# A change to a kernel

A Trainium2 kernel in raw Bass. Each change is traced through the code before it is run; then its result is given, and at the end why.

## The inputs

The reference program's inputs, by name, type and shape:

~~~text
x: float32 [4, 512, 512]
ctx_2048: float32 [4, 1601, 512]
L0_attn_Wi: float32 [512, 512]
L0_attn_Wf: float32 [512, 512]
L0_attn_Wg: float32 [512, 512]
L0_attn_Wo: float32 [512, 512]
L0_attn_gnorm_w: float32 [512]
L0_xattn_Wq: float32 [512, 512]
L0_xattn_Wk: float32 [512, 512]
L0_xattn_Wv: float32 [512, 512]
L0_ffn_w_ln1: float32 [512]
L0_ffn_wq: float32 [512, 512]
L0_ffn_bq: float32 [512]
L0_ffn_wk: float32 [512, 512]
L0_ffn_bk: float32 [512]
L0_ffn_wv: float32 [512, 512]
L0_ffn_bv: float32 [512]
L0_ffn_wo: float32 [512, 512]
L0_ffn_w_ln2: float32 [512]
L0_ffn_w_router: float32 [512, 8]
L0_ffn_w_gate_e: float32 [8, 512, 352]
L0_ffn_w_up_e: float32 [8, 512, 352]
L0_ffn_w_down_e: float32 [8, 352, 512]
L0_ffn_w_sh_gate: float32 [512, 1408]
L0_ffn_w_sh_up: float32 [512, 1408]
L0_ffn_w_sh_down: float32 [1408, 512]
L0_ffn_w_sh_eg: float32 [512, 1]
~~~

## The kernel

This version passes the check below. Parts that the changes do not touch are left out, as marked.

~~~python
import math
from contextlib import ExitStack
import numpy as np
import concourse.bass as bass
from concourse import mybir
F32 = mybir.dt.float32
F32R = mybir.dt.float32r
BF16 = mybir.dt.bfloat16
ALU = mybir.AluOpType
ACT = mybir.ActivationFunctionType
AX_X = mybir.AxisListType.X
P = 128
B, T, H = 4, 512, 512
KC = H // P
TT = T // P
N = 512
XH, XD = 32, 16
CTX = 1601
CT = -(-CTX // P)
# ... lines 20 to 25 left out
NEXP, MI, SI = 8, 352, 1408
IT = [(0, 128), (128, 128), (256, 96)]
# ... lines 28 to 30 left out
UNIT_BUFS = 4
# ... lines 32 to 34 left out
    def done(self, ins):
        ins.then_inc(self.sem, 1)
        self.n += 1
    def wait(self):
        self.eng.wait_ge(self.sem, self.base + self.n)
def apart(eng, sem, value, s_apart):
    eng.wait_ge(sem, value)
    eng.sem_inc(s_apart, 1)
def one(ap):
    return ap.rearrange("p o n -> p (o n)")
PASSED = []
class Memory:
    def __init__(self, nc, stack, tag=""):
        self.nc, self.stack, self.tag, self.sems = nc, stack, tag, []
        stack.callback(self.clear)
    def sb(self, name, shape, dt=F32):
        return self.stack.enter_context(self.nc.sbuf_tensor(self.tag + name, shape, dt))
    def banks(self):
        psum = self.stack.enter_context(self.nc.psum_tensor(self.tag + "psum", [P, 8, N], F32))
        return psum, [psum[:, i, :] for i in range(8)]
    def sem(self, *names):
        got = [self.nc.alloc_semaphore(self.tag + n) for n in names]
        self.sems += got
        return got if len(got) > 1 else got[0]
    def clear(self):
        PASSED.extend(self.sems)
    def clear_passed(self):
        if PASSED:
            self.nc.clear_and_free_semaphores(list(PASSED))
            PASSED.clear()
# ... lines 65 to 69 left out
    def tile(self, name, at, *shape, dt=F32):
        assert at % 8 == 0 and at + math.prod(shape) <= self.columns
        return self.nc.alloc_sbuf_tensor_at(f"{self.name}_{name}", [P, *shape], dt, offset=self.offset + 4 * at)[:]
def identities(nc, ident, ident16):
    with ExitStack() as stack:
        s_id = Memory(nc, stack).sem("identity")
        block = stack.enter_context(nc.Block())
# ... lines 77 to 83 left out
def product3(pe, out, lhs_hi, lhs_lo, rhs_hi, rhs_lo, chunks, first=True, last=True):
    terms = [(a, b) for c in range(chunks) for a, b in ((lhs_hi, rhs_hi), (lhs_hi, rhs_lo), (lhs_lo, rhs_hi))]
    for i, (a, b) in enumerate(terms):
        c = i // 3
        mm = pe.matmul(out, a(c), b(c), start=first and i == 0, stop=last and i == len(terms) - 1)
    return mm
# ... lines 90 to 96 left out
class CrossStart:
    LOADED, SPLIT, MEANS, ROOTS = 4, 2, 3, 2
    def __init__(self, E):
        U = KC * H
# ... lines 101 to 107 left out
class LayerNorm:
    STEPS = 3 * TT
    def __init__(self, dve, X, row, tiles, own, s_ve, s_rstd, s_apart, b):
        self.dve, self.X, self.row, self.own, self.b = dve, X, row, own, b
        self.stats, self.mv, self.ve, self.rstd = tiles
        self.s_ve, self.s_rstd, self.s_apart = s_ve, s_rstd, s_apart
    def tile(self, t):
        return one(self.X[:, bass.ds(self.row(t), 1), :])
# ... lines 116 to 139 left out
def hgrn(nc, X, ident, d):
    with ExitStack() as stack:
        m = Memory(nc, stack, "r_")
        U = KC * H
# ... lines 144 to 169 left out
        _, bank = m.banks()
        gate_bank = lambda n, g: bank[(3 * n + g) % 5]
        y_bank, ss_bank = bank[5:7], bank[7]
# ... lines 173 to 178 left out
        s_whi, s_wlo, s_x, s_xhi, s_xlo = m.sem("whi", "wlo", "x", "xhi", "xlo")
# ... lines 180 to 193 left out
        place = lambda n, g: 2 * g + n if n < 2 else 3 * n + g
# ... lines 195 to 197 left out
        def _(sp):
# ... lines 199 to 201 left out
            for i, t in PIECES[2:]:
# ... lines 203 to 206 left out
                if (i, t) == (2, 3):
                    sp.wait_ge(s_xlo0, KC)
                    sp.dma_start(x_raw[:], d["xT"][:, T:2 * T].rearrange("(k p) n -> p k n", p=P)).then_inc(s_x, 16)
# ... lines 210 to 214 left out
            for b in range(1, B):
                if b > 1:
                    sp.wait_ge(s_xlo, b - 1)
                    sp.dma_start(x_raw[:], d["xT"][:, b * T:(b + 1) * T].rearrange("(k p) n -> p k n", p=P)).then_inc(s_x, 16)
# ... lines 219 to 266 left out
        def _(act):
# ... lines 268 to 283 left out
            def split_x(b):
                act.wait_ge(s_x, b * 16)
# ... lines 286 to 288 left out
            def sigmoids(n, js):
                for j in js:
                    g, s = ((0, 1.0), (1, 1.0), (1, -1.0), (2, 1.0))[j]
                    act.wait_ge(s_gate, place(n, g) + 1)
# ... lines 293 to 341 left out
        def _(dve):
# ... lines 343 to 364 left out
            def gated(n):
                q, t = n % 2, n % KC
                dve.wait_ge(s_sig, n * 4 + 1)
                dve.tensor_tensor(v[:], gate_bank(n, 0), sig[:, q, 0, :], ALU.mult).then_inc(s_v, 1)
                dve.wait_ge(s_v, n + 1)
                dve.wait_ge(s_sig, n * 4 + 3)
                own.done(dve.tensor_tensor(v[:], v[:], sig[:, q, 2, :], ALU.mult))
                own.wait()
                if n == B * KC - 1:
                    low_queries(1)
                if n >= 2:
                    dve.wait_ge(s_acc, n - 1)
                dve.tensor_tensor_scan(o[:, q, :], sig[:, q, 1, :], v[:], 0.0, ALU.mult, ALU.add).then_inc(s_o, 1)
                dve.wait_ge(s_sig, n * 4 + 4)
                dve.tensor_tensor(sg[:], gate_bank(n, 2), sig[:, q, 3, :], ALU.mult).then_inc(s_free, 1)
                dve.wait_ge(s_o, n + 1)
                dve.wait_ge(s_free, n + 1)
                if n == 0:
                    dve.wait_ge(s_gw, 16)
                if n >= 2:
                    dve.wait_ge(s_ohi, n - 1)
                dve.scalar_tensor_tensor(og[:, q, :], o[:, q, :], gw[:, t:t + 1], sg[:], ALU.mult, ALU.mult).then_inc(s_og, 1)
# ... lines 387 to 457 left out
        def _(pe):
# ... lines 459 to 482 left out
            def project(b):
# ... lines 484 to 488 left out
                for t in range(TT):
                    last = pe.matmul(ss_bank[:, t:t + 1], sumsq[:, 1, t * P:(t + 1) * P], ones[:], start=t == 0, stop=True, skip_group_check=True)
# ... lines 491 to 541 left out
class Timeline:
# ... lines 543 to 602 left out
    def softmax(self):
# ... lines 604 to 621 left out
        done, line_up = 0, self.QT + self.KU
# ... lines 623 to 677 left out
        for h in range(1, 2 * B):
            last = put_at["T", self.unit_of("KV", h * CT + CT - 1)]
# ... lines 680 to 683 left out
def cross_attention(nc, X, regions, first, begun, ident, d):
# ... lines 685 to 698 left out
    with ExitStack() as stack:
        m = Memory(nc, stack, "c_")
        R, S, A, Q = regions
        sw_hi, sw_lo, h_hi, h_lo, qk_hi, qk_lo = first
        N = Region(nc, m, "N", 2 * UNIT_BUFS * XH)
# ... lines 704 to 741 left out
        psum, bank = m.banks()
# ... lines 743 to 748 left out
        s_put, s_x, s_t, s_q, s_k, s_v = m.sem("put", "x", "t", "q", "k", "v")
# ... lines 750 to 768 left out
        def _(sp):
            def store_keys(piece):
                _, h, first, tiles = line.parts(piece.i)
# ... lines 772 to 830 left out
                    if (piece.kind, piece.i) == ("T", line.unit_of("KV", tile)):
# ... lines 832 to 950 left out
        def _(dve):
# ... lines 952 to 977 left out
            def take(piece, early, units):
# ... lines 979 to 1005 left out
                if piece.kind == "T":
# ... lines 1007 to 1022 left out
                    dve.tensor_tensor(lo, chunks, hi, ALU.subtract).then_inc(s_t, 1)
                if piece.kind == "O":
# ... lines 1025 to 1028 left out
                    dve.tensor_tensor(on, src[:].rearrange("p (q e) -> p q e", e=32)[:, :, 0:XD],
                                      rec[:].unsqueeze(2).to_broadcast([P, TT * HG, XD]), ALU.mult).then_inc(s_o, 1)
# ... lines 1031 to 1034 left out
                if piece.kind == "H":
# ... lines 1036 to 1038 left out
                    dve.scalar_tensor_tensor(h_lo[:, i, :], src[:], w1[:, i:i + 1], h_hi[:, i, :], ALU.mult, ALU.subtract).then_inc(s_hlo, 1)
# ... lines 1040 to 1065 left out
            def self_attention_ahead(j):
# ... lines 1067 to 1073 left out
                if 4 <= j < 7:
                    dve.wait_ge(s_shi, j - 3)
                    dve.tensor_tensor(sw_lo[j - 4], staged[j - 4], sw_hi[j - 4], ALU.subtract).then_inc(s_slo, 1)
# ... lines 1077 to 1080 left out
            dve.sem_inc(s_x, TT)
            dve.sem_inc(s_q, TT)
            dve.sem_inc(s_ms, begun.MEANS)
            dve.sem_inc(s_clo, begun.SPLIT)
            dve.sem_inc(s_wlo, 1)
# ... lines 1086 to 1124 left out
        def _(pe):
            def emptied(piece):
# ... lines 1127 to 1134 left out
                else:
                    pe.wait_ge({"X": s_x, "Q": s_q, "T": s_t, "O": s_o}[piece.kind], piece.nth)
            def put(piece):
# ... lines 1138 to 1142 left out
                if piece.kind == "X":
                    if i >= (B - 1) * TT:
                        pe.wait_ge(s_norm, LayerNorm.STEPS)
                    for c in range(KC):
                        mm = pe.transpose(dst[:, c * P:(c + 1) * P], X[:, i, c * P:(c + 1) * P], ident[:])
                if piece.kind in ("Q", "KV"):
                    buf = line.job_of(piece.kind, i) % 2
                    lhs = (lambda c: c_hi[:, buf, c, :], lambda c: c_lo[:, buf, c, :])
                    if piece.kind == "Q":
                        pe.wait_ge(s_x, i + 1)
# ... lines 1153 to 1213 left out
            pe.sem_inc(s_put, TT)
# ... lines 1215 to 1228 left out
            keep_busy(pe, bank[0], ident, 10)
WR, LG = 72, 16
def first_step(regions):
    R, S, _, Q = regions
# ... lines 1233 to 1237 left out
def experts_input(regions):
    R, _, A, _ = regions
    hi = [R.tile(f"g_hi{b}", 2 * b * KC * T, KC, T, dt=F32R) for b in range(B - 1)] + [A.tile("g_hi", 0, KC, T, dt=F32R)]
    lo = [R.tile(f"g_lo{b}", (2 * b + 1) * KC * T, KC, T, dt=F32R) for b in range(B - 1)] + [A.tile("g_lo", KC * T, KC, T, dt=F32R)]
    return hi, lo
def experts_start(regions):
    S = regions[1]
    at = 2 * KC * MI
    wr = S.tile("wr", at, KC, WR)
    wr_hi, wr_lo = (S.tile(f"wr{i}", at + i * KC * WR, KC, WR, dt=F32R) for i in (1, 2))
    at += 3 * KC * WR
    return S.tile("up_raw", 0, 2, KC, MI), wr, wr_hi, wr_lo, S.tile("logit", at, B * TT, NEXP + 1), S.tile("w2", at + B * TT * (NEXP + 1), KC)
class Item:
# ... lines 1251 to 1256 stand in the diff
TOPS = (1, 3, 4)
BESIDE = T - P
VALUES = (0, 1, 3, 2)
GATED = {(14, 0): ((0, 0), (0, 1)), (14, 1): ((0, 2), (0, 3)), (15, 0): ((1, 1), (1, 2))}
class Steps:
    N = B * KC
    def __init__(self):
        self.items, self.counts, self.spare, self.user = [], {}, 0, {}
# ... lines 1265 to 1267 left out
        for n in range(self.N):
# ... lines 1269 to 1271 left out
            for r in range(NR):
# ... lines 1273 to 1278 left out
                if r < 2 and n + 2 < self.N:
# ... lines 1280 to 1305 left out
        self.last = [self.item("O", B - 1, t) for t in range(TT)]
# ... lines 1307 to 1312 left out
    def item(self, kind, n, i):
        nth = self.counts[kind] = self.counts.get(kind, 0) + 1
        if kind == "G" and n >= B - 2:
            bank = i
        elif kind == "R" and n == B - 1:
            bank = HEADS_AT_ONCE
        else:
            bank = 6 + self.spare % 2
# ... lines 1321 to 1326 left out
def self_attention(nc, X, regions, first, ahead, hx, slots, ident, ident16, d):
# ... lines 1328 to 1331 left out
    STEPS = line.N
    widths = (T, T, T - ROUNDS[2][0] * P)
    with ExitStack() as stack:
        m = Memory(nc, stack, "s_")
        R, S, A, Q = regions
        w_hi, w_lo, h_hi, h_lo, qk_hi, qk_lo = first
        U = Region(nc, m, "U", 8 * KC * MI)
        up_hi, up_lo = (U.tile(f"s_up{i}", i * 4 * KC * MI, 2, 2, KC, MI, dt=F32R) for i in range(2))
# ... lines 1340 to 1343 left out
        (g_hi, g_lo), (up_raw, wr, wr_hi, wr_lo, logit, w2) = ahead
# ... lines 1345 to 1357 left out
        a = U.tile("s_a", AREA + FULL, T)
# ... lines 1359 to 1368 left out
        psum, bank = m.banks()
# ... lines 1370 to 1376 left out
        s_xd, s_uphi, s_uplo = m.sem("xd", "uphi", "uplo")
# ... lines 1378 to 1380 left out
        s_rec, s_a, s_ahi, s_alo, s_taken, s_x1, s_x = m.sem("rec", "a", "ahi", "alo", "taken", "x1", "x")
# ... lines 1382 to 1390 left out
        def _(sp):
# ... lines 1392 to 1397 left out
            for b in range(B):
                if b == 2:
# ... lines 1400 to 1404 left out
                    sp.wait_ge(s_put, line.find("A", STEPS - 1, 1).index + 1)
# ... lines 1406 to 1421 left out
        def _(pool):
# ... lines 1423 to 1445 left out
            for n in range(2, STEPS):
# ... lines 1447 to 1454 left out
                for i in range(2):
                    pool.wait_ge(s_hi, 2 * (n - 2) + i + 1)
                    pool.tensor_tensor(qk_lo[:, n % 2, i], rot[:, i], qk_hi[:, n % 2, i], ALU.subtract).then_inc(s_lo, 1)
# ... lines 1458 to 1465 left out
        def _(act):
            def squares(kind, b, ts):
                u = line.root(kind, b)
                for t in ts:
# ... lines 1470 to 1473 left out
                    if (kind, b) == ("H", B - 1):
                        act.wait_ge(s_norm, LayerNorm.STEPS)
# ... lines 1476 to 1488 left out
            def take(item):
# ... lines 1490 to 1492 left out
                if copied(item):
                    if item.nth > 2:
                        act.wait_ge(s_x, item.nth - 2)
# ... lines 1496 to 1575 left out
        def _(dve):
# ... lines 1577 to 1628 left out
            def maximum(n, r):
# ... lines 1630 to 1634 left out
                for at, t in zip((0, BESIDE), MAXIMA[r]):
                    dve.reduce_max(topx[:, t // 2, t % 2, ::SD], psum[:, 0:HPC, at:at + (t + 1) * P], AX_X).then_inc(s_top, 1)
            def low_output(n):
                dve.wait_ge(s_ahi, n + 1)
                dve.scalar_tensor_tensor(a_lo[:, n % RING, :], a[:], bv[:, n % KC:n % KC + 1], a_hi[:, n % RING, :], ALU.add, ALU.subtract).then_inc(s_alo, 1)
# ... lines 1640 to 1647 left out
            dve.tensor_tensor(w_lo[3], wo_raw, w_hi[3], ALU.subtract).then_inc(s_wlo, 1)
            dve.wait_ge(s_wlo, 1)
            dve.memset(ones, 1.0).then_inc(s_ones, 1)
            for n in range(STEPS):
                b, c = divmod(n, KC)
                if n == STEPS - 2:
                    dve.wait_ge(s_wrhi, 1)
                    dve.tensor_tensor(wr_lo, wr, wr_hi, ALU.subtract).then_inc(s_wr, 1)
# ... lines 1656 to 1692 left out
                if n < STEPS - 1:
                    dve.reciprocal(a[:], sum_bank).then_inc(s_rec, 1)
                    dve.wait_ge(s_rec, n + 1)
                    dve.tensor_tensor(a[:], o_bank, a[:], ALU.mult).then_inc(s_a, 1)
                for item in behind:
                    take(item)
            def last_low(t):
                ts = slice(t * P, (t + 1) * P)
                dve.wait_ge(s_ahi, STEPS + t)
                out = a_lo[:, (STEPS - 1) % RING, ts]
                dve.scalar_tensor_tensor(out, a[:, ts], bv[:, KC - 1:KC], a_hi[:, (STEPS - 1) % RING, ts], ALU.add, ALU.subtract).then_inc(s_alo, 1)
            for t in range(TT):
                ts = slice(t * P, (t + 1) * P)
                dve.reciprocal(a[:, ts], sum_bank[:, ts]).then_inc(s_rec, 1)
                dve.wait_ge(s_rec, STEPS + t)
                dve.tensor_tensor(a[:, ts], o_bank[:, ts], a[:, ts], ALU.mult).then_inc(s_a, 1)
# ... lines 1709 to 1711 left out
            def low_weights(j):
                dve.wait_ge(s_uphi, j + 1)
                dve.tensor_tensor(up_lo[:, 0, j, :, 0:CHUNKS[0] * P], up_raw[:, j, :, 0:CHUNKS[0] * P], up_hi[:, 0, j, :, 0:CHUNKS[0] * P], ALU.subtract).then_inc(s_uplo, 1)
            for item in line.last[0:1] + line.ahead[0:2] + line.last[1:2] + line.ahead[2:4] + line.last[2:3]:
                take(item)
            dve.wait_ge(s_lo, 2 * (STEPS - 2))
            dve.wait_ge(s_st, STEPS * NR)
# ... lines 1719 to 1730 left out
        def _(pe):
            rows = [slice(SD * j, SD * j + SD) for j in range(HPC)]
            def put(item, part=None):
# ... lines 1734 to 1739 left out
                k0, chunks = {None: (0, KC), 0: (0, KC - 1), 1: (KC - 1, 1)}[part]
# ... lines 1741 to 1786 left out
            def maxima(n, r):
                p, ts = n % 2, MAXIMA[r]
                first, wide = ts[0] * P, len(ts)
# ... lines 1790 to 1812 left out
            def weighted(n, r):
                c, b = n % KC, n // KC
                pe.wait_ge(s_ex, n * NR + r + 1)
                if r == 0 and n:
                    pe.wait_ge(s_a, n)
# ... lines 1818 to 1838 left out
            for n in range(STEPS):
                more = n + 1 < STEPS
                for r in range(NR):
# ... lines 1842 to 1858 left out
                    weighted(n, r)
                    if parted:
                        put(parted, 1)
                    for item in late:
# ... lines 1863 to 1870 stand in the diff
                if t < 2:
                    pe.wait_ge(s_xs, line.root("O", B - 1) * TT + t + 1)
                else:
                    pe.wait_ge(s_xd, t - 1)
                for item in line.behind:
# ... lines 1876 to 1881 stand in the diff
TW = 256
PAIRS, SINGLES = 16, 7
HALVES = 2 * PAIRS + SINGLES
NTILES = PAIRS + SINGLES
SLOTS = HALVES * P
def order_of_tiles():
    out, pair = [], 0
    for single in range(SINGLES):
        upto = (single + 1) * PAIRS // SINGLES
        out += [*range(pair, upto), PAIRS + single]
        pair = upto
# ... lines 1893 to 1919 left out
def moe(nc, X, regions, ahead, begun, hx, slots, ident, d, out):
    NR = NEXP + 1
    NI = len(IT)
    NTILE = B * TT
    UNITS = len(CHUNKS)
    passes = schedule()
    NP = len(passes)
    stages = passes[-1].stage + 1
    first = [next(x.p for x in passes if x.stage == w) for w in range(stages)]
# ... lines 1929 to 1935 left out
    parts = lambda w: NI if routed(w) else CHUNKS[unit_of(w)]
# ... lines 1937 to 1940 left out
    with ExitStack() as stack:
        m = Memory(nc, stack, "m_")
        R, S, A, Q = regions
        (h_hi, h_lo), (up_raw, _, _, _, logit, w2) = ahead
        dn_raw, dn_lo = Q.tile("m_dn_raw", 0, NI, H), Q.tile("m_dn_lo", NI * H, NI, H, dt=F32R)
# ... lines 1946 to 1951 stand in the diff
        ring = [dn_raw[:, NI - 1], spare]
        RINGS = len(ring)
        U = Region(nc, m, "U", 8 * KC * MI)
        offset, up_hi, up_lo = begun
        assert U.offset == offset
        sig, act_f = work[:, 0], work[:, 1]
        half = m.sb("half", [P, TT])
        prob = m.sb("prob", [P, NTILE, NEXP])
# ... lines 1960 to 1966 stand in the diff
        few_f = equal_f[:, 2 * NTILES * NEXP:2 * NTILES * NEXP + NEXP * NTILE]
        mask = m.sb("mask", [P, NEXP, NTILE], BF16)
        lower = m.sb("lower", [P, P], BF16)
        ones = m.sb("ones", [P, P], BF16)
# ... lines 1971 to 1974 left out
        at_s += NTILE * NEXP * NEXP // 2
        upto, place = (S.tile(f"m_place{i}", at_s + i * NEXP * NTILE, NEXP * NTILE) for i in range(2))
        at_s += 2 * NEXP * NTILE
        slot_f, chosen = (S.tile(f"m_slot{i}", at_s + i * 2 * NTILE, 2, NTILE) for i in range(2))
        at_s += 4 * NTILE
        mv, ve = S.tile("m_mv", at_s, TT, 2), S.tile("m_ve", at_s + 2 * TT, TT)
        at_s = 2 * KC * T - 2 * NEXP * NTILE
        restart = S.tile("m_restart", at_s, NEXP * NTILE)
        rank = S.tile("m_rank", at_s + NEXP * NTILE, NTILE, NEXP)
        np_e, ns_e, pairs_e, singles_e, pair_at, turn_e, single_at, shift, below = (restart[:, i * NEXP:(i + 1) * NEXP] for i in range(9))
        picked = m.sb("picked", [P, NTILE, NEXP])
        expert = m.sb("expert", [P, NTILES])
        slot = m.sb("slot", [P, 2, NTILE], mybir.dt.int32)
# ... lines 1988 to 1990 left out
        shared_w = m.sb("shared_w", [P, NTILE])
        stats = m.sb("stats", [P, TT, 6])
        rstd = m.sb("rstd", [P, TT])
        shift_n = restart[:, 9 * NEXP:9 * NEXP + TT]
        t_hi, t_lo = ([R.tile(f"m_t{i}{j}", (4 * i + j) * KC * TW, KC, TW, dt=F32R) for i in range(2)] for j in range(2))
        hs = R.tile("m_hs", 2 * KC * TW, 2, TW // P, H)
        ys = R.tile("m_ys", 6 * KC * TW, 2 * TW // P, H)
        cg = hs.rearrange("p a s n -> p (a s) n")
# ... lines 1999 to 2006 stand in the diff
        s_mask, s_pre, s_slot, s_soft = m.sem("mask", "pre", "slot", "soft")
        s_ring, s_scat = m.sem(*[f"ring{i}" for i in range(RINGS)]), m.sem(*[f"scat{i}" for i in range(RINGS)])
        s_up, s_uphi, s_uplo = m.sem("gate_in", "up_in"), m.sem("gate_hi", "up_hi"), m.sem("gate_lo", "up_lo")
# ... lines 2010 to 2012 left out
        s_gu, s_sig, s_t1, s_a, s_ahi, s_alo, s_y, s_x = m.sem("gu", "sig", "t1", "a", "ahi", "alo", "y", "x")
# ... lines 2014 to 2016 left out
        s_shift, s_last, s_scaled = m.sem("shift", "last", "scaled")
        s_ve, s_rstd, s_fin, s_out, s_own2 = m.sem("ve", "rstd", "fin", "out", "own2")
        m.clear_passed()
        block = stack.enter_context(nc.Block())
        @block.sync
        def _(sp):
            def load_half(w, j):
                unit = unit_of(w)
                if w:
                    sp.wait_ge(s_uplo[j], w)
# ... lines 2027 to 2034 left out
            def load_rows(tile):
                if 3 <= tile < NTILES and passes[R0 + tile - 3].turned:
                    sp.wait_ge(s_up_picked[1], 16 * tile)
                if tile == 0:
                    sp.wait_ge(s_gu, 2 * base(R0 - 1))
                    for i in range(RINGS):
                        sp.wait_ge(s_scat[i], 16 * 2 * len(range(i, NTILE, RINGS)))
                elif tile == 1:
                    sp.wait_ge(s_gu, 2 * base(R0 - 1))
# ... lines 2044 to 2082 left out
        def _(pool):
# ... lines 2084 to 2087 left out
            pool.memset(restart[:], 1.0).then_inc(s_const, 1)
# ... lines 2089 to 2097 left out
            pool.memset(restart[:].rearrange("p (e t) -> p e t", e=NEXP)[:, :, 0:1], 0.0).then_inc(s_const, 1)
# ... lines 2099 to 2111 left out
            def pick_up(tile):
                for j in range(2):
                    pool.wait_ge(s_uplo[j], UNITS + tile)
                    pool.indirect_dma_start(up_raw[:, j].rearrange("p k n -> p (k n)"), None, d["up"],
                                            bass.IndirectOffsetOnAxis(up_row[:, j, ORDER[tile]:ORDER[tile] + 1], 0)).then_inc(s_up_picked[j], 16)
            def pick_down(tile):
                pool.wait_ge(s_dnlo, UNITS + tile)
                if tile == 0:
                    for i in range(RINGS):
                        pool.wait_ge(s_scat[i], 16 * 2 * len(range(i, NTILE, RINGS)))
# ... lines 2122 to 2146 left out
        def _(act):
            def split_up(w, j):
# ... lines 2149 to 2152 left out
                if w >= 2:
                    act.wait_ge(s_gu, 2 * base(first[w - 1]))
                act.activation(up_hi[:, w % 2, j, :, 0:cols(w)], up_raw[:, j, :, 0:cols(w)], ACT.Copy).then_inc(s_uphi[j], 1)
            def split_down(w):
                if routed(w):
                    act.wait_ge(s_dn_picked, 16 * (w - UNITS + 1))
                else:
                    act.wait_ge(s_dn, 16 * (w + 1 if w < UNITS else w - NTILES + 1))
                if w:
                    act.wait_ge(s_y, ysub(first[w]))
                act.activation(dn_hi[:, 0:parts(w)], dn_raw[:, 0:parts(w)], ACT.Copy).then_inc(s_dnhi, 1)
            def high_rows(tile):
                if tile >= 2:
                    act.wait_ge(s_gu, 2 * base(R0 + tile - 1))
                if tile == 0:
                    act.wait_ge(s_gu, 2 * base(R0 - 1))
                if tile == 1:
                    act.wait_ge(s_gu, 2 * base(R0))
# ... lines 2171 to 2175 left out
            for j in range(2):
                act.sem_inc(s_uphi[j], 1)
            act.wait_ge(s_mid, 1)
            act.activation(prob[:], prob[:], ACT.Exp).then_inc(s_ex, 1)
            act.activation(shared_w[:].unsqueeze(2), logit[:, :, NEXP:NEXP + 1], ACT.Sigmoid).then_inc(s_sg, 1)
            split_down(0)
            for x in passes:
# ... lines 2183 to 2185 left out
                def sigmoid(i):
                    n, rows = base(p) + i, x.chunks[i][1]
                    act.wait_ge(s_gu, 2 * n + 1)
                    if n:
                        act.wait_ge(s_t1, n)
                    act.activation(sig[0:rows, 0:width], gu_bank[n % 2][0][0:rows, 0:width], ACT.Sigmoid).then_inc(s_sig, 1)
                def high_act(i):
                    n, rows = base(p) + i, x.chunks[i][1]
                    act.wait_ge(s_a, n + 1)
                    if p >= 2:
                        act.wait_ge(s_y, ysub(p - 1))
                    act.activation(a_hi[0:rows, p % 2, i, 0:width], act_f[0:rows, 0:width], ACT.Copy).then_inc(s_ahi, 1)
                def high_turned():
                    act.wait_ge(s_turned, turned_before(p) + 1)
                    act.wait_ge(s_y, ysub(p - 1))
                    act.activation(a_hi[:, p % 2, :, 0:P], gu_bank[base(p) % 2][0][:, 0:NI * P].rearrange("p (i n) -> p i n", i=NI), ACT.Copy).then_inc(s_ahi, 1)
                def results():
                    for s in range(prev.subs):
# ... lines 2204 to 2207 left out
                        act.activation(ys[:, n % NY], y_bank[s], ACT.Copy).then_inc(s_ye, 1)
                fresh = first[w] == p and w + 1 < stages
                single = len(x.chunks) == 1
# ... lines 2211 to 2255 left out
        def _(dve):
            def split_up(w, j):
                dve.wait_ge(s_uphi[j], w + 1)
                dve.tensor_tensor(up_lo[:, w % 2, j, :, 0:cols(w)], up_raw[:, j, :, 0:cols(w)], up_hi[:, w % 2, j, :, 0:cols(w)], ALU.subtract).then_inc(s_uplo[j], 1)
            def split_down(w):
                dve.wait_ge(s_dnhi, w + 1)
                dve.tensor_tensor(dn_lo[:, 0:parts(w)], dn_raw[:, 0:parts(w)], dn_hi[:, 0:parts(w)], ALU.subtract).then_inc(s_dnlo, 1)
            for j in range(2):
                dve.sem_inc(s_uplo[j], 1)
            def gated(x, i, half=None):
                n, rows, width = base(x.p) + i, x.chunks[i][1], x.across
                if half != 1:
                    dve.wait_ge(s_sig, n + 1)
                    if n:
                        dve.wait_ge(s_alo, n)
                        dve.wait_ge(s_ahi, n)
                    dve.tensor_tensor(act_f[0:rows, 0:width], gu_bank[n % 2][0][0:rows, 0:width], sig[0:rows, 0:width], ALU.mult).then_inc(s_t1, 1)
                if half == 0:
                    return
                dve.wait_ge(s_t1, n + 1)
                dve.wait_ge(s_gu, n * 2 + 2)
                dve.tensor_tensor(act_f[0:rows, 0:width], act_f[0:rows, 0:width], gu_bank[n % 2][1][0:rows, 0:width], ALU.mult).then_inc(s_a, 1)
            def low_act(x, i):
                n, rows, width = base(x.p) + i, x.chunks[i][1], x.width
                dve.wait_ge(s_ahi, n + 1)
                dve.tensor_tensor(a_lo[0:rows, x.p % 2, i, 0:width], act_f[0:rows, 0:width], a_hi[0:rows, x.p % 2, i, 0:width], ALU.subtract).then_inc(s_alo, 1)
            def low_turned(x):
                n = base(x.p)
                dve.wait_ge(s_ahi, n + 1)
                dve.tensor_tensor(a_lo[:, x.p % 2, :, 0:P], gu_bank[n % 2][0][:, 0:NI * P].rearrange("p (i n) -> p i n", i=NI),
                                  a_hi[:, x.p % 2, :, 0:P], ALU.subtract).then_inc(s_alo, 1)
# ... lines 2287 to 2289 left out
            dve.tensor_tensor(prob[:], logit[:, :, 0:NEXP], small[:].unsqueeze(2).to_broadcast([P, NTILE, NEXP]), ALU.subtract).then_inc(s_mid, 1)
# ... lines 2291 to 2294 left out
            own.wait()
            own.done(dve.tensor_tensor(prob[:], prob[:], small[:].unsqueeze(2).to_broadcast([P, NTILE, NEXP]), ALU.mult))
            own.wait()
            shape = [P, NTILE, NEXP, NEXP]
# ... lines 2299 to 2331 stand in the diff
                    own.wait()
                    own.done(dve.tensor_reduce(chosen[:, r, :], picked[:], AX_X, ALU.add))
                    own.wait()
            def places():
                each = lambda ap: ap.unsqueeze(2).to_broadcast([P, NEXP, NTILE])
                per_tile = lambda ap: ap.unsqueeze(1).to_broadcast([P, NTILES, NEXP])
                halves = count_f[:].unsqueeze(2).to_broadcast([P, NTILES, NEXP])
                placed = by_expert(place[:])
                behind = few_f
                own.done(dve.tensor_scalar(below, ranks_f[:, 0:NEXP], -float(NEXP), None, ALU.add))
                own.done(dve.tensor_reduce(np_e, few[:, :, 1::2], AX_X, ALU.add))
                own.done(dve.tensor_reduce(ns_e, few[:, :, 0::2], AX_X, ALU.add))
                own.wait()
                own.done(dve.tensor_tensor(ns_e, ns_e, np_e, ALU.subtract))
# ... lines 2346 to 2348 left out
                own.done(dve.tensor_tensor(pair_at, pairs_e, np_e, ALU.subtract))
                own.wait()
                pairs = pairs_e[:, NEXP - 1:NEXP]
                own.done(dve.scalar_tensor_tensor(turn_e, singles_e, pairs, ns_e, ALU.add, ALU.subtract))
                own.wait()
                own.done(dve.tensor_scalar(single_at, turn_e, float(PAIRS), pairs, ALU.min, ALU.max))
# ... lines 2355 to 2398 left out
            def shared_down(x, only=None):
                for t in range(TT) if only is None else (only,):
                    q = x.group * TT + t
                    dve.wait_ge(s_y, ysub(x.p) + t + 1)
                    if t == 0 and x.p > S2:
                        dve.wait_ge(s_cmb, 2 * min(NTILE, (x.p - S2) * MIX))
                    dve.scalar_tensor_tensor(X[:, q, :], y_bank[t], shared_w[:, q:q + 1], X[:, q, :], ALU.mult, ALU.add).then_inc(s_x, 1)
            def low_rows(tile):
                width = passes[R0 + tile].width
                for k in range(KC):
                    dve.wait_ge(s_thi, KC * tile + k // 2 * 2 + 2)
                    dve.scalar_tensor_tensor(t_lo[tile % 2][:, k, 0:width], t_bank[k // 2][:, (k % 2) * TW:(k % 2) * TW + width], w2[:, k:k + 1],
                                             t_hi[tile % 2][:, k, 0:width], ALU.mult, ALU.subtract).then_inc(s_tlo, 1)
            def combine(p, q):
                for r in range(2):
# ... lines 2414 to 2417 left out
                    else:
                        dve.wait_ge(s_x, xsub(p))
                    dve.scalar_tensor_tensor(X[:, q, :], cg[:, c % NY], chosen[:, r, q:q + 1], X[:, q, :], ALU.mult, ALU.add).then_inc(s_cmb, 1)
            for x in passes:
# ... lines 2422 to 2424 left out
                single = len(x.chunks) == 1
# ... lines 2426 to 2435 left out
                if p:
                    gated(x, 0)
                if p and single:
                    low_act(x, 0)
                if fresh:
                    split_up(w + 1, 0)
                if p and not single:
                    low_act(x, 0)
# ... lines 2444 to 2448 left out
                if 0 <= late < NTILE:
                    combine(p, late)
                if p in (S2 + 5, S2 + 7, NP - 1):
                    dve.wait_ge(s_cmb, 2 * min(NTILE, late + 1))
                    if p == NP - 1:
                        dve.wait_ge(s_x, xsub(p))
                    done = norm(2 if p == NP - 1 else (p - S2 - 5) // 2, 0)
                    for t in range(TT):
                        done.statistics(t)
                    done.variances()
                if first[w] == p and w and x.shared:
# ... lines 2460 to 2470 stand in the diff
                    for t in range(TT):
                        dve.sem_inc(s_fin, 1)
                if p == NP - 1:
                    shifts(3)
                if 0 <= late + 1 < NTILE:
                    combine(p, late + 1)
# ... lines 2477 to 2485 stand in the diff
                shared_down(passes[NP - 1], t)
                dve.wait_ge(s_x, xsub(NP - 1) + t + 1)
                final.statistics(t)
            final.variances()
# ... lines 2490 to 2492 left out
        def _(pe):
            def turn(tile):
                if tile < 2:
                    pe.wait_ge(s_x, xsub(R0 - 1 + tile))
# ... lines 2497 to 2505 left out
            def turn_act(n):
                pe.wait_ge(s_a, n + 1)
                for i in range(NI):
                    mm = pe.transpose(gu_bank[n % 2][0][:, i * P:(i + 1) * P], act_f[:, i * P:(i + 1) * P], ident[:])
                mm.then_inc(s_turned, 1)
            def down(x):
                p = x.p
                prev = passes[p - 1] if p else None
                pe.wait_ge(s_alo, base(p + 1))
                pe.wait_ge(s_dnlo, x.stage + 1)
# ... lines 2516 to 2525 stand in the diff
                    for i, (r0, rows) in enumerate(x.inner):
                        for a, w in ((a_hi, dn_hi), (a_hi, dn_lo), (a_lo, dn_hi)):
# ... lines 2528 to 2533 stand in the diff
                    hi, lo = h_hi[x.group], h_lo[x.group]
                else:
                    hi, lo = t_hi[x.tile % 2], t_lo[x.tile % 2]
                    pe.wait_ge(s_tlo, KC * (x.tile + 1))
                for j in range(2):
                    if p:
                        pe.wait_ge(s_uplo[j], w + 1)
                if x.turned:
                    n = base(p)
                    pe.wait_ge(s_a, n - 1)
                    for j in range(2):
                        product3(pe, gu_bank[n % 2][j][:, 0:MI], lambda c: hi[:, c, 0:P], lambda c: lo[:, c, 0:P],
                                 lambda c: up_hi[:, w % 2, j, c, :], lambda c: up_lo[:, w % 2, j, c, :], KC).then_inc(s_gu, 1)
# ... lines 2547 to 2550 left out
                    continue
                for i, (r0, rows) in enumerate(x.chunks):
                    n = base(p) + i
                    if n >= 2:
                        pe.wait_ge(s_a, n - 1)
                        if n - 2 in turned_chunks:
                            pe.wait_ge(s_alo, n - 1)
                    for j in range(2):
                        if n == 0:
                            pe.wait_ge(s_uplo[j], 1)
                        if i == 0 and j == 1 and p and passes[p - 1].turned:
# ... lines 2562 to 2576 stand in the diff
            pe.wait_ge(s_dnlo, x.stage + 1)
            for i, (r0, rows) in enumerate(x.chunks):
                pe.wait_ge(s_alo, base(p) + i + 1)
                for t in range(TT):
                    if i == 0:
                        pe.wait_ge(s_x, xsub(p - 1) + t + 1)
                    ts = slice(t * P, (t + 1) * P)
                    for a, w in ((a_hi, dn_hi), (a_hi, dn_lo), (a_lo, dn_hi)):
                        mm = pe.matmul(y_bank[t], a[0:rows, p % 2, i, ts], w[0:rows, i, :],
                                       start=i == 0 and a is a_hi and w is dn_hi, stop=i == len(x.chunks) - 1 and a is a_lo)
                    if i == len(x.chunks) - 1:
                        mm.then_inc(s_y, 1)
def program(nc, d, out, stop_after=9):
    with ExitStack() as stack:
        m = Memory(nc, stack)
        stack.callback(nc.all_engine_barrier)
        stack.callback(m.clear_passed)
        X = m.sb("X", [P, B * TT, H])
        ident = m.sb("ident", [P, P])
        ident16 = m.sb("ident16", [P, P], BF16)
        identities(nc, ident, ident16)
        begun = hgrn(nc, X, ident, d)
        regions = [Region(nc, m, name, n * KC * H) for name, n in (("R", 6), ("S", 2), ("A", 6), ("Q", 2))]
        first = first_step(regions)
        ahead = experts_input(regions), experts_start(regions)
        if stop_after > 1:
            cross_attention(nc, X, regions, first, begun, ident, d)
        if stop_after > 2:
            hx = nc.dram_tensor("hx", (B * T, H), F32).ap()
            slots = nc.dram_tensor("slots", (SLOTS, H), F32).ap()
            weights = self_attention(nc, X, regions, first, ahead, hx, slots, ident, ident16, d)
# ... lines 2608 to 2611 left out
        block = stack.enter_context(nc.Block())
# ... lines 2613 to 2673 left out
~~~

## The check

Each version is built for the chip and then run in the instruction-level simulator with its race detector on. The run must end, and the outputs must be finite and agree with the reference within bounds. A version can fail by a data race, a semaphore race, a deadlock, NaN or inf, wrong values, a read of memory that it has not written, or a refusal by the build. The simulator fills memory that was never written with NaN and refuses most reads of bytes that still belong to an earlier tile. The race detector takes semaphore waits and drains, with what follows from them, as order. Queue order serves between TensorE's matmuls and transposes, except in the row-tile case below; on another engine it does not order a compute instruction's write after an earlier compute instruction's read, whatever the distance. It also counts as data races, when nothing orders them, two engines on one PSUM bank and 32-partition quadrant, reads included; two matmuls from different row tiles of one tiling mode into one bank and quadrant; and two Pool instructions in which different Q7 cores both read or both write the same 16 partitions, the cores being counted from each operand's start partition. A wait on an engine's compute instruction covers its earlier compute instructions. Most reads of SBUF or PSUM bytes last written under another tensor's name are refused, padding included.

## Change 1, to the kernel above

~~~diff
--- before.py
+++ after.py
@@ -1251,6 +1251,7 @@
     def __init__(self, kind, n, i, index, nth, bank, old):
         self.kind, self.n, self.i, self.index, self.nth, self.bank, self.old = kind, n, i, index, nth, bank, old
 HEADS_AT_ONCE = P // SD
+GATE_BANK = HEADS_AT_ONCE + 1
 ROUNDS = ((0,), (1, 3), (2,))
 MAXIMA = ((3,), (2, 0), (1,))
 NR = len(ROUNDS)
@@ -1863,8 +1864,14 @@
                         put(item)
                 if more:
                     put(line.turn[n + 1])
+            def first_gate(k0):
+                product3(pe, bank[GATE_BANK], lambda k: up_hi[:, 0, 0, k0 + k, 0:P], lambda k: up_lo[:, 0, 0, k0 + k, 0:P],
+                         lambda k: g_hi[0][:, k0 + k, :], lambda k: g_lo[0][:, k0 + k, :], KC // 2, first=k0 == 0, last=k0 > 0)
             for item in line.ahead + line.last + line.between:
                 put(item)
+            pe.wait_ge(s_a, STEPS + TT - 1)
+            pe.wait_ge(s_uplo, 1)
+            first_gate(0)
             for item in line.behind:
                 pe.wait_ge(signal(item.old), item.old.nth)
             for t in range(TT):
@@ -1876,6 +1883,7 @@
                     mm = pe.transpose(bank_of(item)[:, t * P:(t + 1) * P], xs[:, t, item.i * P:(item.i + 1) * P], ident[:])
                     if t == TT - 1:
                         mm.then_inc(s_put, 1)
+            first_gate(KC // 2)
             for item in line.end:
                 put(item)
     return U.offset, up_hi, up_lo
@@ -1946,6 +1954,7 @@
         work = Q.tile("m_work", 2 * NI * H, 2, T)
         at_s, at_a = 2 * KC * MI, 2 * KC * T
         a_hi, a_lo = (A.tile(f"m_a{i}", at_a + i * 2 * NI * T, 2, NI, T, dt=F32R) for i in range(2))
+        above_f = A.tile("m_above", at_a + (2 * NI - 1) * T, T)
         at_a += 4 * NI * T
         dn_hi = A.tile("m_dn_hi", at_a, NI, H, dt=F32R)
         spare = A.tile("m_spare", at_a + NI * H, H)
@@ -1960,7 +1969,7 @@
         small = m.sb("small", [P, NTILE])
         before = m.sb("before", [P, NEXP, NEXP])
         ranks_f = m.sb("ranks_f", [P, 2 * NEXP])
-        above = act_f.bitcast(BF16).rearrange("p (t i j) -> p t i j", t=NTILE, i=NEXP)
+        above = above_f.bitcast(BF16).rearrange("p (t i j) -> p t i j", t=NTILE, i=NEXP)
         equal_f = S.tile("m_equal", at_s, NTILE * NEXP * NEXP // 2)
         equal = equal_f.bitcast(BF16).rearrange("p (t i j) -> p t i j", t=NTILE, i=NEXP)
         compared, matched = (equal_f[:, i * NTILES * NEXP:(i + 1) * NTILES * NEXP].rearrange("p (j e) -> p j e", e=NEXP) for i in range(2))
@@ -1999,8 +2008,8 @@
         NY = 2 * TW // P
         _, bank = m.banks()
         s_apart = m.sem("apart")
-        gu_bank = [(bank[0], bank[1]), (bank[2], bank[3])]
-        y_bank = bank[4:8]
+        gu_bank = [(bank[GATE_BANK], bank[0]), (bank[2], bank[3])]
+        y_bank = [bank[4], bank[1], bank[6], bank[7]]
         pre_bank, tot_bank = bank[6], bank[7]
         t_bank = [bank[6], bank[7]]
         s_const, s_ex, s_mid, s_sg, s_placed = m.sem("const", "ex", "mid", "sg", "placed")
@@ -2299,33 +2308,36 @@
             pi, pj = prob[:].unsqueeze(3).to_broadcast(shape), prob[:].unsqueeze(2).to_broadcast(shape)
             dve.wait_ge(s_const, 12)
             own.done(dve.tensor_tensor(above, pj, pi, ALU.is_gt))
+            gated(passes[0], 0)
             own.done(dve.tensor_tensor(equal, pj, pi, ALU.is_equal))
+            low_act(passes[0], 0)
+            split_down(0)
             own.wait()
             own.done(dve.tensor_tensor(equal, equal, before[:].unsqueeze(1).to_broadcast(shape), ALU.mult))
+            gated(passes[0], 1)
             own.wait()
             own.done(dve.tensor_tensor(above, above, equal, ALU.add))
+            low_act(passes[0], 1)
             own.wait()
             own.done(dve.tensor_reduce(rank[:], above, AX_X, ALU.add))
             own.wait()
             dve.tensor_scalar(mask[:].rearrange("p e t -> p t e"), rank[:], 2.0, None, ALU.is_lt).then_inc(s_mask, 1)
-            gated(passes[0], 0)
-            low_act(passes[0], 0)
-            split_down(0)
             own.done(dve.tensor_copy(count_f[:], count_i[:]))
             own.done(dve.tensor_copy(part_f[:], part_i[:]))
             own.done(dve.tensor_copy(ranks_f[:], ranks_i))
             by_expert = lambda ap: ap.rearrange("p (e t) -> p e t", e=NEXP)
-            dve.wait_ge(s_pre, 2)
-            own.done(dve.tensor_tensor_scan(upto[:], restart[:], tot_bank[:, 0:P], 0.0, ALU.mult, ALU.add))
-            own.wait()
-            own.done(dve.tensor_tensor(place[:], upto[:], tot_bank[:, 0:P], ALU.subtract))
-            total = by_expert(upto[:])[:, :, NTILE - 1]
             few = few_f.rearrange("p (e k) -> p e k", e=NEXP)
-            start = ranks_f[:].unsqueeze(1).to_broadcast([P, NEXP, 2 * NEXP])
-            own.done(dve.scalar_tensor_tensor(few, start, float(P), total.unsqueeze(2).to_broadcast([P, NEXP, 2 * NEXP]), ALU.mult, ALU.is_lt))
-            own.wait()
-            dve.tensor_tensor(place[:], place[:], pre_bank[:, 0:P], ALU.add).then_inc(s_placed, 1)
-            dve.wait_ge(s_placed, 1)
+            def counts():
+                dve.wait_ge(s_pre, 2)
+                own.done(dve.tensor_tensor_scan(upto[:], restart[:], tot_bank[:, 0:P], 0.0, ALU.mult, ALU.add))
+                own.wait()
+                own.done(dve.tensor_tensor(place[:], upto[:], tot_bank[:, 0:P], ALU.subtract))
+                total = by_expert(upto[:])[:, :, NTILE - 1]
+                start = ranks_f[:].unsqueeze(1).to_broadcast([P, NEXP, 2 * NEXP])
+                own.done(dve.scalar_tensor_tensor(few, start, float(P), total.unsqueeze(2).to_broadcast([P, NEXP, 2 * NEXP]), ALU.mult, ALU.is_lt))
+                own.wait()
+                dve.tensor_tensor(place[:], place[:], pre_bank[:, 0:P], ALU.add).then_inc(s_placed, 1)
+                dve.wait_ge(s_placed, 1)
             def shares():
                 for r in range(2):
                     own.done(dve.scalar_tensor_tensor(picked[:], rank[:], float(r), prob[:], ALU.is_equal, ALU.mult))
@@ -2460,11 +2472,11 @@
                     split_down(w)
                 if p + 1 < NP and not passes[p + 1].shared:
                     low_rows(passes[p + 1].tile)
-                if not single:
+                if not single and p:
                     gated(x, 1)
                 if not x.shared:
                     split_down(w)
-                if not single:
+                if not single and p:
                     low_act(x, 1)
                 if p in (S2 + 5, S2 + 7):
                     done.scale()
@@ -2477,9 +2489,10 @@
                 if len(x.chunks) > 2:
                     gated(x, 2)
                     low_act(x, 2)
-                if p == 0:
+                if p == 1:
+                    counts()
                     places()
-                if p == 1:
+                if p == 2:
                     shares()
             final = norm(passes[NP - 1].group, -TT)
             for t in range(TT):
@@ -2516,10 +2529,11 @@
                 for t in range(x.subs):
                     ts = slice(t * P, (t + 1) * P)
                     if prev is None:
-                        if t >= 2:
-                            pe.wait_ge(s_placed, 1)
+                        pass
                     elif prev.shared:
                         pe.wait_ge(s_x, xsub(p - 1) + t + 1)
+                        if p == 1 and t >= 2:
+                            pe.wait_ge(s_placed, 1)
                     elif t < prev.subs:
                         pe.wait_ge(s_ye, esub(p - 1) + t + 1)
                     k = 0
@@ -2528,6 +2542,7 @@
                             mm = pe.matmul(y_bank[t], a[0:rows, p % 2, i, ts], w[0:rows, i, :], start=k == 0, stop=k == 3 * len(x.inner) - 1)
                             k += 1
                     mm.then_inc(s_y, 1)
+            pe.sem_inc(s_gu, 1)
             for x in passes:
                 p, w = x.p, x.stage
                 if x.shared:
@@ -2562,15 +2577,18 @@
                             turn_act(n - 1)
                         if i == 1 and j == 1 and p + 1 < NP and not passes[p + 1].shared:
                             turn(passes[p + 1].tile)
+                        if n == 0 and j == 0:
+                            continue
                         product3(pe, gu_bank[n % 2][j][0:rows, 0:x.width],
                                  lambda c: up_hi[:, w % 2, j, c, r0:r0 + rows], lambda c: up_lo[:, w % 2, j, c, r0:r0 + rows],
                                  lambda c: hi[:, c, 0:x.width], lambda c: lo[:, c, 0:x.width], KC).then_inc(s_gu, 1)
                     if i == 0 and p:
                         down(passes[p - 1])
                     if i == 1:
-                        if p == 0:
+                        if p == 1:
                             pe.wait_ge(s_mask, 1)
                             pe.wait_ge(s_const, 12)
+                            pe.wait_ge(s_x, TT)
                             pe.matmul(pre_bank[:, 0:P], lower[:], mask[:].rearrange("p e t -> p (e t)"), start=True, stop=True).then_inc(s_pre, 1)
                             pe.matmul(tot_bank[:, 0:P], ones[:], mask[:].rearrange("p e t -> p (e t)"), start=True, stop=True).then_inc(s_pre, 1)
             x, p = passes[NP - 1], NP - 1
~~~

### Trace

1. The diff, hunk by hunk.
- `GATE_BANK = HEADS_AT_ONCE + 1`: a PSUM bank index.
- Self-attention PE: new `first_gate(k0)` accumulates the gate product of pass 0, chunk 0 into `bank[GATE_BANK]` in two halves. It reads `up_hi`, `up_lo`, `g_hi[0]`, `g_lo[0]`. New waits: `s_a >= STEPS + TT - 1`, `s_uplo >= 1`.
- `first_gate(KC // 2)` follows the `line.behind` transposes.
- MoE: new tile `above_f` (`m_above`) in region A; `above` moves there from `act_f`.
- `gu_bank[0] = (bank[GATE_BANK], bank[0])`; `y_bank = [4, 1, 6, 7]`.
- DVE: `gated`/`low_act` for chunks 0 and 1 of pass 0 and `split_down(0)` move into the ranking block; the scan block becomes `counts()`.
- `counts()`, `places()` run at p == 1, `shares()` at p == 2.
- PE `down`: the `s_placed` wait moves to p == 1, t >= 2.
- PE: `pe.sem_inc(s_gu, 1)`; product (n 0, j 0) skipped; pre/tot matmuls move to p == 1 behind `s_x >= TT`.

2. Which bank is `GATE_BANK`? SD is left out. `Steps.item` gives banks `i` to "G" items with `n >= B - 2`, `HEADS_AT_ONCE` to the last "R" items, 6 and 7 to the spare ones; `maximum` reads `psum[:, 0:HPC, ...]`. With `y_bank` holding 4, 1, 6, 7 and `gu_bank` holding 0, 2, 3, only the value 5 avoids a double use, which means SD = 32 and HEADS_AT_ONCE = 4. The definitions of `o_bank` and `sum_bank` are left out; the new wait on `s_a` concerns them.

3. Counting `s_a` in self-attention. STEPS = `B * KC` = 16, TT = 4. The loop increments under `if n < STEPS - 1`, giving 15. The tail `for t in range(TT)` increments once per t:
- t = 0: reciprocal reads `sum_bank[:, 0:128]`, multiply reads `o_bank[:, 0:128]`, `s_a` = 16.
- t = 1: 17. t = 2: 18.
- t = 3: reads columns 384:512 of both banks, `s_a` = 19.
The passing wait `dve.wait_ge(s_rec, STEPS + t)` agrees: 15 earlier increments plus t + 1 is 16 + t. The new wait is 16 + 4 − 1 = 19, the final value. It covers every DVE read of `o_bank` and `sum_bank`, whichever of them is bank 5.

4. Operands of `first_gate`. `low_weights(j)` waits `s_uphi >= j + 1`, then writes `up_lo[:, 0, j, :, 0:CHUNKS[0] * P]` and increments `s_uplo`. Value 1 is j = 0 if calls ascend, covering `up_hi[:, 0, 0]` through the ACT wait and `up_lo[:, 0, 0]` directly. Columns 0:128 lie inside that range. Could PE block for ever there? `low_weights` is defined just before the DVE takes `line.last[0:1] + line.ahead[0:2] ... line.last[2:3]`, all of which PE has issued before the new waits. The call of `low_weights(0)` sits in lines left out, so whether a `line.behind` item precedes it cannot be read. The writers of `g_hi[0]`, `g_lo[0]` and the PE waits on them are also left out; batch 0 is the earliest of four batches, and `put(item)` over `line.between` precedes the read.

5. The split accumulation. KC // 2 = 2. `first_gate(0)` issues 6 matmuls on k = 0, 1, with start on the first only. `first_gate(2)` issues 6 on k = 2, 3, stop on the last. The output is [128, 512] fp32, one bank. In between, transposes write `bank_of(item)`. The Trainium skill, PSUM — Partial Sum Buffer, states that `first_mm` clears bits only in the bank holding its output. The printed bank rules give `i`, 4, 6 or 7; for i below 4 none is bank 5, and the open group keeps its bits.

6. Crossing into MoE. The skipped product had `up_hi[:, 0, 0, c, r0:r0 + rows]` and `h_hi[x.group]`; `h_hi` is the `g_hi` of `ahead`, the same tiles. Equality needs group 0, r0 = 0, rows 128, width 512 for pass 0; `schedule()` is left out. `pe.sem_inc(s_gu, 1)` is a sequencer increment, and the same skill page warns that such an increment does not signal matmul completion. So `act.wait_ge(s_gu, 1)` alone does not order the sigmoid after `first_gate`. The order has to come from the end of the `nc.Block()`. The printed `act.sem_inc(s_uphi[j], 1)` and `dve.sem_inc(s_uplo[j], 1)` stand for `up_hi`/`up_lo` written in the earlier block, which shows the block boundary ordering SBUF work. `psum` is reallocated as `m_psum` over `s_psum`, so ACT and DVE read bank 5 under a new name. The check refuses most reads of bytes written under another name. Whether PSUM tensors from `Memory.banks` fall under it cannot be settled from the printed lines; this stays open and is the main risk.

7. `s_gu` counts. The `sem_inc` gives 1, (n 0, j 1) gives 2, (n 1, j 0) gives 3. `sigmoid` waits 2n + 1 and `gated` waits 2n + 2, both unchanged. The `sem_inc` precedes every matmul increment in the block, so value 1 has one source.

8. `above_f`. Offset `at_a + 5 * T` is `a_hi[:, 1, 2, :]` (index 1·3 + 2 = 5). Size: 16·8·8 bf16 = 2048 bytes = 512 columns. DVE writes all of it with `is_gt` before any read. `high_act` writes that slot only at an odd p with i = 2, after `s_a >= n + 1`, incremented by a later DVE `gated`; that covers the `tensor_reduce` reading `above`. PE reads only `[0:rows]` and columns that `high_act` has rewritten under `m_a0`.

9. DVE neighbours. `gated(passes[0], 0)` now writes `act_f` while `above` lives elsewhere. `gated(passes[0], 1)`, n = 1, waits `s_alo >= 1` and `s_ahi >= 1` before overwriting `act_f`. It needs `s_gu >= 4` from PE, which reaches n = 1 without `s_mask`. Each `own.wait()` still separates `above`/`equal` writes from their readers.

10. Banks 6 and 7. PE order at p = 1: chunk 0, `down(passes[0])` writes y banks 4, 1, 6, 7, chunk 1, then pre/tot after `s_x >= 4`, which covers the four reads in `shared_down(passes[0])`. DVE runs that function in pass 1 (lines partly left out) before `counts()` at the end of pass 1, so `s_pre` arrives. `down(passes[1])` runs at p = 2 and waits `s_placed >= 1` before t = 2, 3; `counts()` comes at the end of pass 1 and needs nothing of `down(passes[1])`, so no cycle forms. `turn` into `t_bank` comes later on PE provided R0 exceeds 2. Bank 1 is now only a y bank, and bank 0 only an up bank.

11. Delayed `places()` and `shares()`. The Pool scatters wait on signals in lines left out; `chosen` is read by `combine` on DVE, after the routed passes. A cycle would need an early pass to wait on a scatter; the printed scatter waits guard tile 0 of the routed stage only.

12. Weighing. No printed line gives a certain fault. The counts close: `pe.wait_ge(s_a, STEPS + TT - 1)` equals 19 and frees bank 5 for the riskiest new write, and `s_x >= TT` with `s_placed` guards banks 6 and 7. The open risks, in order: the read of bank 5 under `m_psum`, which could be refused as another tile's data; a hang from the one-pass delay of `places()`. The forecast is a pass, with moderate confidence.

Verdict before the run: it passes the check (chance of passing: 57 in 100).

### Result

The version read memory that it had not written, or went out of bounds.

~~~text
RuntimeError: Attempt to read data for psum tensor m_psum (id: 4) accessed memory that's potentially conflicting with
  - s_psum (line 53, 
~~~

## Trying a fix

Step 6 found this fault: bank 5, written through `s_psum` by `first_gate`, is read in the next phase through `m_psum`, the tensor with id 4. Line 53 belongs to `s_psum`; the message is cut after it. Both phases need one PSUM tensor.

~~~diff
--- before.py
+++ after.py
@@ -44,4 +44,5 @@
     return ap.rearrange("p o n -> p (o n)")
 PASSED = []
+SHARED = []
 class Memory:
     def __init__(self, nc, stack, tag=""):
@@ -51,5 +52,5 @@
         return self.stack.enter_context(self.nc.sbuf_tensor(self.tag + name, shape, dt))
     def banks(self):
-        psum = self.stack.enter_context(self.nc.psum_tensor(self.tag + "psum", [P, 8, N], F32))
+        psum = SHARED[0] if SHARED else self.stack.enter_context(self.nc.psum_tensor(self.tag + "psum", [P, 8, N], F32))
         return psum, [psum[:, i, :] for i in range(8)]
     def sem(self, *names):
@@ -2621,4 +2622,6 @@
             cross_attention(nc, X, regions, first, begun, ident, d)
         if stop_after > 2:
+            SHARED.append(m.banks()[0])
+            stack.callback(SHARED.clear)
             hx = nc.dram_tensor("hx", (B * T, H), F32).ap()
             slots = nc.dram_tensor("slots", (SLOTS, H), F32).ap()
~~~

`program` now owns one tensor from before `self_attention` until its stack closes, so `first_gate` and `gu_bank[0][0]` use one name. It is allocated after `cross_attention` has released its banks, so all eight should fit. No address, wait or count changes. Risks are a left-out later phase that allocates PSUM itself, a left-out argument of pass 0 that differs from the early product, and a hang or race from the delayed `places()` that the refusal hid. A pass is likelier than not. Chance of passing: 77 in 100.

The patched version passed the check.

The run confirms that one shared tensor passes the check; no hang or race showed from the delayed `places()` (not run on a chip). The patch only quiets the check: no instruction, wait or bank changes, and nothing of the change is lost. Step 6 did not find the fault outright: it says "this stays open". The forecast's other risks guessed at left-out lines; none appeared.

## Why change 1 failed

The check's statement decides the case: most reads of SBUF or PSUM bytes last written under another tensor's name are refused, and the message shows that this read, of PSUM, is one of them. Before the change, `product3` wrote `gu_bank[0][0]`, then `bank[0]`, under the phase's own name before the first read. Both phase tensors span all of PSUM, so the bank held the intended product; the objection is the checker's only (not run on a chip).

The trace in hindsight. Step 6 reached the place and left it open: "Whether PSUM tensors from `Memory.banks` fall under it cannot be settled from the printed lines". It could be. The rule as stated has no exception for PSUM, and `self.tag + "psum"` with tags `"s_"` and `"m_"` gives two names. With `if n == 0 and j == 0: continue`, nothing writes `gu_bank[0][0]` under the new name before `sigmoid(0)`, so the refusal did not depend on the schedule. Step 12's "No printed line gives a certain fault" is therefore false. Step 6 cited `up_hi`/`up_lo` only for order across the block boundary, and the patched version's pass agrees with that order; those tiles are returned by `self_attention` and keep their name, so they say nothing about the name rule. The counts of steps 3, 5, 7 and 8 hold. The hang suspected from delaying `places()` did not occur: the patched version keeps those lines and passes.

To carry over. When a change moves a write into an earlier phase and leaves its result, in PSUM or in SBUF, for a later phase, check whether both phases address the bytes through the same tensor. If they use different tensors and the later phase does not write those bytes under its own name before it reads them, the check refuses most such reads.
